# A change to a kernel

A Trainium2 kernel in Tile for eight cores. Each change is traced through the code before it is run; then its result is given, and at the end why.

## The inputs

From the reference program:

~~~python
kernel_name = 'mk_seq_postln_d1_jaxref_r4_fd86f1'
_drawn_inputs = setup_float32
def setup_float32(seed: int=0):
    np.random.seed(seed)
    _w = jnp.asarray
    def _L0_attn_setup():
        import math
        import jax, jax.numpy as jnp
        import numpy as np
        N_HEADS = 16
        D_EMBED = 256
        key = jax.random.key(0)
        ks = jax.random.split(key, 5)
        b, l, d = (2, 512, D_EMBED)
        return {'x': jax.random.normal(ks[0], (b, l, d), dtype=jnp.float32), 'w_in': jax.random.normal(ks[1], (3 * d, d), dtype=jnp.float32) * 0.02, 'b_in': jax.random.normal(ks[2], (3 * d,), dtype=jnp.float32) * 0.02, 'w_out': jax.random.normal(ks[3], (d, d), dtype=jnp.float32) * 0.02, 'b_out': jax.random.normal(ks[4], (d,), dtype=jnp.float32) * 0.02}
    _L0_attn_in = _L0_attn_setup()
    def _L0_ffn_setup():
        import jax, jax.numpy as jnp
        import numpy as np
        N_HEAD = 16
        N_ACTIVE = 4
        D_MODEL = 256
        D_ATTN = 64
        B = 4
        S = 512
        key = jax.random.key(0)
        ks = jax.random.split(key, 6)
        sc = 1.0 / np.sqrt(D_MODEL).astype(np.float32)
        return {'x': jax.random.normal(ks[0], (B, S, D_MODEL), jnp.float32), 'Wq': jax.random.normal(ks[1], (D_MODEL, N_HEAD * D_ATTN), jnp.float32) * sc, 'bq': jnp.zeros((N_HEAD * D_ATTN,), jnp.float32), 'Wk': jax.random.normal(ks[2], (D_MODEL, N_HEAD * D_ATTN), jnp.float32) * sc, 'bk': jnp.zeros((N_HEAD * D_ATTN,), jnp.float32), 'Wv': jax.random.normal(ks[3], (D_MODEL, N_HEAD * D_ATTN), jnp.float32) * sc, 'bv': jnp.zeros((N_HEAD * D_ATTN,), jnp.float32), 'Wr': jax.random.normal(ks[4], (D_MODEL, N_HEAD), jnp.float32) * sc, 'br': jnp.zeros((N_HEAD,), jnp.float32), 'Wo': jax.random.normal(ks[5], (N_ACTIVE * D_ATTN, D_MODEL), jnp.float32) * (1.0 / np.sqrt(N_ACTIVE * D_ATTN).astype(np.float32)), 'bo': jnp.zeros((D_MODEL,), jnp.float32)}
    _L0_ffn_in = _L0_ffn_setup()
    _d = {'L0_attn_x': _L0_attn_in['x'], 'L0_attn_w_in': _L0_attn_in['w_in'], 'L0_attn_b_in': _L0_attn_in['b_in'], 'L0_attn_w_out': _L0_attn_in['w_out'], 'L0_attn_b_out': _L0_attn_in['b_out'], 'L0_ffn_Wq': _L0_ffn_in['Wq'], 'L0_ffn_bq': _L0_ffn_in['bq'], 'L0_ffn_Wk': _L0_ffn_in['Wk'], 'L0_ffn_bk': _L0_ffn_in['bk'], 'L0_ffn_Wv': _L0_ffn_in['Wv'], 'L0_ffn_bv': _L0_ffn_in['bv'], 'L0_ffn_Wr': _L0_ffn_in['Wr'], 'L0_ffn_br': _L0_ffn_in['br'], 'L0_ffn_Wo': _L0_ffn_in['Wo'], 'L0_ffn_bo': _L0_ffn_in['bo']}
    _x0 = _d['L0_attn_x']
    _d['L0_attn_x'] = jax.random.normal(jax.random.fold_in(jax.random.key(0), 1), (4, 2048, 256), dtype=_x0.dtype)
    del _x0
    return _d
def setup_float32(seed=0):
    import zlib
    import numpy as np
    out = dict(_drawn_inputs(seed))
    spreads = {'L0_ffn_bq': (0.0, 0.8),
     'L0_ffn_bk': (0.0, 0.8),
     'L0_ffn_bv': (0.0, 0.1),
     'L0_ffn_br': (0.0, 0.1),
     'L0_ffn_bo': (0.0, 0.1)}
    factors = {'L0_attn_b_in': 5.613}
    for name, (base, spread) in spreads.items():
        noise = np.random.default_rng([zlib.crc32(name.encode()), seed]).standard_normal(out[name].shape)
        drawn = base * np.exp(spread * noise) if base else spread * noise
        out[name] = jnp.asarray(drawn.astype(out[name].dtype))
    for name, factor in factors.items():
        out[name] = (out[name] * factor).astype(out[name].dtype)
    return out
def setup_inputs():
    return {k: jnp.asarray(v).astype(jnp.bfloat16) for k, v in setup_float32(0).items()}
~~~

## The kernel

This version passes the check below.

~~~python
import concourse.bass as bass
import concourse.tile as tile
from concourse import mybir
BF = mybir.dt.bfloat16
F32 = mybir.dt.float32
I32 = mybir.dt.int32
U32 = mybir.dt.uint32
ALU = mybir.AluOpType
ACT = mybir.ActivationFunctionType
EPS = 1e-5
def input_shard_spec():
    return {"L0_attn_x": (("core_a", "core_b"), None, None)}
def kernel(tc, ins, outs):
    nc = tc.nc
    out = outs[0]
    x = ins["L0_attn_x"]
    w_in, b_in = ins["L0_attn_w_in"], ins["L0_attn_b_in"]
    w_out, b_out = ins["L0_attn_w_out"], ins["L0_attn_b_out"]
    Wq, Wk, Wv = ins["L0_ffn_Wq"], ins["L0_ffn_Wk"], ins["L0_ffn_Wv"]
    bq, bv = ins["L0_ffn_bq"], ins["L0_ffn_bv"]
    Wr, br = ins["L0_ffn_Wr"], ins["L0_ffn_br"]
    Wo, bo = ins["L0_ffn_Wo"], ins["L0_ffn_bo"]
    with (
        tc.manual_schedule(engines={mybir.EngineType.PE, mybir.EngineType.Activation, mybir.EngineType.Pool}),
        tc.sbuf_pool(name="const", bufs=1) as cp,
        tc.sbuf_pool(name="work", bufs=3) as wp,
        tc.sbuf_pool(name="pp", bufs=12) as ppool,
    ):
        xT = [cp.tile([128, 2, 512], BF, name=f"xT{g}") for g in range(4)]
        woutT = cp.tile([128, 2, 256], BF, name="woutT")
        wv_sb = cp.tile([128, 2, 256], BF, name="wv_sb")
        wk_sb = cp.tile([128, 2, 1024], BF, name="wk_sb")
        wq_sb = cp.tile([128, 2, 1024], BF, name="wq_sb")
        wvv_sb = cp.tile([128, 2, 1024], BF, name="wvv_sb")
        bir_sb = cp.tile([1, 768], BF, name="bir_sb")
        bout_sb = cp.tile([1, 256], BF, name="bout_sb")
        wr_sb = cp.tile([128, 2, 16], BF, name="wr_sb")
        br_sb = cp.tile([1, 16], BF, name="br_sb")
        bq_sb = cp.tile([128, 16], BF, name="bq_sb")
        bv_sb = cp.tile([128, 1024], BF, name="bv_sb")
        bo_sb = cp.tile([1, 256], BF, name="bo_sb")
        wvin = w_in[:, :].rearrange("(c i t d) f -> i d c t f", c=2, i=8, t=3)
        ones_sb = cp.tile([128, 128], BF, name="ones_sb")
        nc.vector.memset(ones_sb[:], 1.0)
        ident = cp.tile([128, 128], BF, name="ident")
        nc.gpsimd.affine_select(out=ident[:], in_=ones_sb[:], pattern=[[-1, 128]],
                                compare_op=ALU.is_equal, fill=0.0, base=0, channel_multiplier=1)
        nc.sync.dma_start_transpose(out=woutT[:], in_=w_out[:, :])
        nc.scalar.dma_start(out=bir_sb[:], in_=b_in[:].unsqueeze(0))
        for i in range(8):
            eng = nc.scalar if i < 5 else nc.gpsimd
            eng.dma_start(out=wv_sb[i * 16:(i + 1) * 16, :, :], in_=wvin[i, :, :, 2, :])
        for g in range(4):
            nc.sync.dma_start_transpose(out=xT[g][:], in_=x[0, g * 512:(g + 1) * 512, :])
        nc.gpsimd.dma_start(out=bout_sb[:], in_=b_out[:].unsqueeze(0))
        nc.sync.dma_start(out=wk_sb[:], in_=Wk[:, :].rearrange("(c p) f -> p c f", p=128))
        nc.sync.dma_start(out=wq_sb[:], in_=Wq[:, :].rearrange("(c p) f -> p c f", p=128))
        nc.sync.dma_start(out=wvv_sb[:], in_=Wv[:, :].rearrange("(c p) f -> p c f", p=128))
        nc.gpsimd.dma_start(out=wr_sb[:], in_=Wr[:, :].rearrange("(c p) f -> p c f", p=128))
        nc.gpsimd.dma_start(out=br_sb[:], in_=br[:].unsqueeze(0))
        for r in range(2):
            nc.gpsimd.dma_start(out=bq_sb[r * 64:(r + 1) * 64, :],
                                in_=bq[:].rearrange("(h d) -> d h", d=64), allow_slow_non_contiguous=True)
        nc.gpsimd.dma_start(out=bv_sb[:], in_=bv[:].unsqueeze(0).broadcast_to((128, 1024)))
        nc.gpsimd.dma_start(out=bo_sb[:], in_=bo[:].unsqueeze(0))
        zer = cp.tile([128, 512], BF, name="zer")
        nc.vector.memset(zer[:], 0.0)
        mhalf = cp.tile([128, 4], F32, name="mhalf")
        nc.vector.memset(mhalf[:], -0.5)
        brow = cp.tile([128, 256], BF, name="brow")
        nc.vector.memset(brow[:], 0.0)
        one32 = cp.tile([1, 1], F32, name="one32")
        nc.vector.memset(one32[:], 1.0)
        V = [cp.tile([128, 2, 4, 65], BF, name=f"V{i}") for i in range(8)]
        for i in range(8):
            nc.gpsimd.memset(V[i][:, :, :, 64:65], 1.0)
        bip = cp.tile([1, 2, 128], BF, name="bip")
        bvi_sb = cp.tile([128, 2], BF, name="bvi_sb")
        wc = cp.tile([128, 2, 256], BF, name="wc")
        bc32 = cp.tile([1, 256], F32, name="bc32")
        x1 = cp.tile([128, 16, 256], BF, name="x1")
        x1T = cp.tile([128, 2, 2048], BF, name="x1T")
        wr32 = cp.tile([128, 2, 16], F32, name="wr32")
        br32 = cp.tile([1, 16], F32, name="br32")
        xm = cp.tile([128, 2], F32, name="xm")
        v8 = cp.tile([1, 8], F32, name="v8")
        i8 = cp.tile([1, 8], U32, name="i8")
        nc.gpsimd.tensor_copy(wr32[:], wr_sb[:])
        nc.gpsimd.tensor_scalar(br32[:], br_sb[:], 2048.0, None, ALU.mult)
        with tc.psum_pool(name="ps1", bufs=1) as ps1:
            def warm(n):
                w = ps1.tile([128, 512], F32, name="warm")
                for _ in range(n):
                    nc.tensor.matmul(w[:], lhsT=zer[:, 0:128], rhs=zer[:], start=True, stop=True)
            pm = ps1.tile([128, 512], F32, name="pm")
            if True:
                warm(14)
                pwc = ps1.tile([128, 2, 256], F32, name="pwc", tag="y", bufs=3)
                for ic in range(2):
                    nc.tensor.matmul(pwc[:, ic, :], lhsT=wv_sb[:, 0, ic * 128:(ic + 1) * 128], rhs=woutT[:, 0, :],
                                     start=ic == 0, stop=False, skip_group_check=True)
                    nc.tensor.matmul(pwc[:, ic, ic * 128:(ic + 1) * 128], lhsT=ident[:], rhs=ident[:], start=False, stop=False,
                                     skip_group_check=True)
                    nc.tensor.matmul(pwc[:, ic, :], lhsT=wv_sb[:, 1, ic * 128:(ic + 1) * 128], rhs=woutT[:, 1, :],
                                     start=False, stop=True, skip_group_check=True)
                nc.vector.tensor_copy(wc[:, 0], pwc[:, 0])
                nc.scalar.copy(wc[:, 1], pwc[:, 1])
                nc.vector.tensor_copy(bip[:].rearrange("p c (i d) -> p (c i) d", d=16),
                                      bir_sb[:].rearrange("p (h t d) -> p h t d", t=3, d=16)[:, :, 2])
                pbi = ps1.tile([128, 512], F32, name="pbi", tag="px1", bufs=2)
                for c in range(2):
                    nc.tensor.matmul(pbi[:, c:c + 1], lhsT=bip[:, c, :], rhs=ones_sb[0:1, 0:1], start=True, stop=True)
                nc.vector.tensor_copy(bvi_sb[:], pbi[:, 0:2])
                pb = ps1.tile([1, 512], F32, name="pb", tag="px1", bufs=2)
                for c in range(2):
                    nc.tensor.matmul(pb[:, 0:256], lhsT=bvi_sb[:, c:c + 1], rhs=woutT[:, c, :], start=c == 0, stop=c == 1)
                nc.vector.tensor_tensor(bc32[:], pb[:, 0:256], bout_sb[:], ALU.add)
                nc.vector.tensor_copy(brow[0:1, :], bc32[:])
                nc.vector.tensor_tensor(brow[32:33, :], bc32[:], brow[0:1, :], ALU.subtract)
                def s1_tail(u):
                    px1 = ps1.tile([128, 2, 2, 256], BF, name="px1", bufs=2)
                    for j in range(2):
                        t = u * 2 + j
                        for c in range(2):
                            nc.tensor.matmul(pm[:, c:c + 1], lhsT=x1[:, t, c * 128:(c + 1) * 128], rhs=ones_sb[:, 0:1],
                                             start=t == 0 and c == 0, stop=t == 15, skip_group_check=True)
                        for c in range(2):
                            nc.tensor.transpose(px1[:, 0, c, j * 128:(j + 1) * 128], x1[:, t, c * 128:(c + 1) * 128], ident[:])
                    if u % 2 == 0:
                        nc.vector.tensor_copy(x1T[:, :, u * 256:(u + 1) * 256], px1[:, 0])
                    else:
                        nc.scalar.copy(x1T[:, :, u * 256:(u + 1) * 256], px1[:, 0])
                warm(6)
                for u in range(8):
                    y = ps1.tile([128, 2, 256], F32, name="y", bufs=3)
                    nc.tensor.matmul(y[:], lhsT=ones_sb[:], rhs=brow[:].unsqueeze(1).broadcast_to((128, 2, 256)),
                                     start=True, stop=False, skip_group_check=True)
                    for j in range(2):
                        o = u % 2 * 256 + j * 128
                        for c in range(2):
                            nc.tensor.matmul(y[:, j, :], lhsT=xT[u // 2][:, c, o:o + 128], rhs=wc[:, c, :], start=False, stop=c == 1, skip_group_check=True)
                    st = wp.tile([128, 2, 6], F32, name="st")
                    mv = wp.tile([128, 2, 2], F32, name="mv")
                    for j in range(2):
                        nc.vector.bn_stats(st[:, j, :], y[:, j, :])
                    for j in range(2):
                        nc.vector.bn_aggr(mv[:, j, :], st[:, j, :])
                    rstd = wp.tile([128, 2], F32, name="rstd")
                    nc.gpsimd.tensor_scalar(rstd[:], mv[:, :, 1], EPS, None, ALU.add)
                    nc.gpsimd.tensor_tensor(rstd[:], rstd[:], mhalf[:, 0:2], ALU.pow)
                    nmr = wp.tile([128, 2], F32, name="nmr")
                    nc.vector.scalar_tensor_tensor(nmr[:], mv[:, :, 0], -1.0, rstd[:], ALU.mult, ALU.mult)
                    for j in range(2):
                        nc.scalar.activation(x1[:, u * 2 + j, :], y[:, j, :], ACT.Identity, bias=nmr[:, j:j + 1], scale=rstd[:, j:j + 1])
                    if u >= 2:
                        s1_tail(u - 2)
                s1_tail(6)
                s1_tail(7)
                nc.vector.tensor_copy(xm[:], pm[:, 0:2])
                warm(1)
                pl = ps1.tile([1, 512], F32, name="pl", tag="px1", bufs=2)
                nc.tensor.matmul(pl[:, 0:16], lhsT=one32[:], rhs=br32[:], start=True, stop=False)
                for c in range(2):
                    nc.tensor.matmul(pl[:, 0:16], lhsT=xm[:, c:c + 1], rhs=wr32[:, c, :], start=False, stop=c == 1)
                warm(10)
                nc.vector.max(v8[:], pl[:, 0:16])
                nc.vector.max_index(i8[:], v8[:], pl[:, 0:16])
        wqs = cp.tile([128, 2, 256], BF, name="wqs")
        wks = cp.tile([128, 2, 256], BF, name="wks")
        wvs = cp.tile([128, 2, 256], BF, name="wvs")
        bqs = cp.tile([128, 2], F32, name="bqs")
        bvs = cp.tile([128, 256], BF, name="bvs")
        for p in range(2):
            eng, cpy = (nc.vector, nc.vector.tensor_copy) if p == 0 else (nc.scalar, nc.scalar.copy)
            hs = [eng.value_load(i8[0:1, a:a + 1], min_val=0, max_val=15) for a in (2 * p, 2 * p + 1)]
            for w_s, w in ((wks, wk_sb), (wqs, wq_sb)):
                for r in range(2):
                    a = p * 2 + r
                    cpy(w_s[:, :, a * 64:(a + 1) * 64], w[:, :, bass.ds(hs[r] * 64, 64)])
            for r in range(2):
                cpy(bqs[r * 64:(r + 1) * 64, p:p + 1], bq_sb[r * 64:(r + 1) * 64, bass.ds(hs[r], 1)])
        for a in range(4):
            asl = slice(a * 64, (a + 1) * 64)
            hp = nc.gpsimd.value_load(i8[0:1, a:a + 1], min_val=0, max_val=15)
            nc.gpsimd.tensor_copy(wvs[:, :, asl], wvv_sb[:, :, bass.ds(hp * 64, 64)])
            nc.gpsimd.tensor_copy(bvs[:, asl], bv_sb[:, bass.ds(hp * 64, 64)])
        fi = cp.tile([1, 4], F32, name="fi")
        nc.gpsimd.tensor_copy(fi[:], i8[:, 0:4])
        cmpm = cp.tile([1, 4, 4], F32, name="cmpm")
        for a in range(4):
            nc.gpsimd.tensor_scalar(cmpm[:, a, :], fi[:], fi[:, a:a + 1], None, ALU.is_lt)
        rkf = cp.tile([1, 4], F32, name="rkf")
        nc.vector.tensor_reduce(rkf[:], cmpm[:], mybir.AxisListType.X, ALU.add)
        rki = cp.tile([1, 4], I32, name="rki")
        nc.vector.tensor_copy(rki[:], rkf[:])
        wo_sb = cp.tile([128, 2, 256], BF, name="wo_sb")
        for a in range(4):
            p, r = a // 2, a % 2
            rk = nc.sync.value_load(rki[0:1, a:a + 1], min_val=0, max_val=3)
            nc.sync.dma_start(out=wo_sb[r * 64:(r + 1) * 64, p, :], in_=Wo[bass.ds(rk * 64, 64), :])
        half = nc.tensor.snap(nc.tensor.partition_id() % 2 * 1024, min_val=0, max_val=1024)
        QT = [cp.tile([128, 2, 256], BF, name=f"QT{i}") for i in range(4)]
        KT = [cp.tile([128, 2, 512], BF, name=f"KT{i}") for i in range(4)]
        blocks = [[0, 1], [2, 3], [4, 5], [6], [7]]
        steps = [(b, i) for b, ts in enumerate(blocks) for i in range(8 * len(ts))]
        with (
            tc.psum_pool(name="ps", bufs=2, reuse_waits="tile") as ps,
            tc.psum_pool(name="pacc", bufs=1, reuse_waits="tile") as pacc,
        ):
            def proj_k(n, p):
                pk = ps.tile([128, 512], F32, name="pk", tag="aux")
                for c in range(2):
                    nc.tensor.matmul(pk[:], lhsT=wks[:, c, p * 128:(p + 1) * 128], rhs=x1T[:, c, n * 512:(n + 1) * 512],
                                     start=c == 0, stop=c == 1)
                if n == 0:
                    nc.scalar.copy(KT[n][:, p, :], pk[:])
                else:
                    nc.vector.tensor_copy(KT[n][:, p, :], pk[:])
            def proj_q(n):
                pq = ps.tile([128, 2, 256], F32, name="pq", tag="aux")
                for p in range(2):
                    for c in range(2):
                        nc.tensor.matmul(pq[:, p, :], lhsT=wqs[:, c, p * 128:(p + 1) * 128],
                                         rhs=x1T[:, c, bass.ds(half + n * 256, 256)],
                                         start=c == 0, stop=c == 1)
                for p in range(2):
                    nc.vector.tensor_scalar(QT[n][:, p, :], pq[:, p, :], bqs[:, p:p + 1], None, ALU.add)
            def proj_v(n):
                pv = ps.tile([128, 2, 256], F32, name="pv", tag="aux")
                for u in range(2):
                    kt = n * 2 + u
                    for c in range(2):
                        nc.tensor.matmul(pv[:, u, :], lhsT=x1T[:, c, kt * 128:(kt + 1) * 128], rhs=wvs[:, c, :],
                                         start=c == 0, stop=c == 1)
                for u in range(2):
                    nc.vector.tensor_tensor(V[n][:, u, :, 0:64], pv[:, u, :].rearrange("p (h d) -> p h d", h=4),
                                            bvs[:].rearrange("p (h d) -> p h d", h=4), ALU.add)
            Ps, Ss = {}, {}
            def qk(s):
                b, i = steps[s]
                ts = blocks[b]
                n = len(ts)
                S = ps.tile([128, 2, 2, 256], F32, name="S", tag="S")
                for u in range(3 - n):
                    kt = i * (3 - n) + u
                    ksl = slice((kt % 4) * 128, (kt % 4 + 1) * 128)
                    q0 = ts[0] % 2 * 128
                    for p in range(2):
                        for r in range(2):
                            nc.tensor.matmul(S[:, r, p, u * 128 * n:(u + 1) * 128 * n] if n == 1 else S[:, r, p, :],
                                             lhsT=KT[kt // 4][r * 64:(r + 1) * 64, p, ksl],
                                             rhs=QT[ts[0] // 2][r * 64:(r + 1) * 64, p, q0:q0 + 128 * n], start=True, stop=True)
                Ss[s] = S
            def ex(s):
                P = ppool.tile([128, 2, 2, 256], BF, name="P")
                nc.scalar.activation(P[:], Ss.pop(s)[:], ACT.Exp, scale=0.125)
                Ps[s] = P
            accs = {}
            def av(s):
                b, i = steps[s]
                ts = blocks[b]
                n = len(ts)
                P = Ps.pop(s)
                for m in range(2):
                    t, kt = (ts[m], i) if n == 2 else (ts[0], 2 * i + m)
                    if t not in accs:
                        accs[t] = pacc.tile([128, 4, 65], F32, name=f"acc{t}", tag=f"acc{t % 2}")
                    for a in range(4):
                        p, r = a // 2, a % 2
                        nc.tensor.matmul(accs[t][:, a, :], lhsT=P[:, r, p, m * 128:(m + 1) * 128],
                                         rhs=V[kt // 2][:, kt % 2, a, :], start=kt == 0 and a == 0, stop=kt == 15,
                                         skip_group_check=True)
            gats = [cp.tile([128, 8, len(ts), 256], BF, name=f"gat{i}") for i, ts in enumerate(blocks)]
            ov = out[:, :, :].rearrange("b (h t p) f -> p (b h) t f", h=2, t=8)
            with tc.collective(replica_groups=[list(range(8))], shared_outs=[t[:] for t in gats], sems=len(blocks)) as cc:
                def tail_a(b):
                    ts = blocks[b]
                    n = len(ts)
                    rec = wp.tile([128, 2, 4, 1], F32, name="rec")
                    O = wp.tile([128, 2, 4, 64], BF, name="O")
                    for m, t in enumerate(ts):
                        nc.vector.reciprocal(rec[:, m], accs[t][:, :, 64:65])
                        nc.vector.tensor_tensor(O[:, m], accs[t][:, :, 0:64], rec[:, m].broadcast_to((128, 4, 64)), ALU.mult)
                    return O
                def tail_b(b, O):
                    ts = blocks[b]
                    n = len(ts)
                    po = ps.tile([128, 2, 2, 256], BF, name="po", tag="aux")
                    for m in range(n):
                        for c in range(2):
                            nc.tensor.transpose(po[:, 0, m, c * 128:(c + 1) * 128], O[:, m, c * 2:(c + 1) * 2, :].rearrange("p a d -> p (a d)"), ident[:])
                    OT = wp.tile([128, 2, 256], BF, name="OT")
                    nc.vector.tensor_copy(OT[:, 0:n], po[:, 0, 0:n])
                    return OT
                def tail_c(b, OT):
                    ts = blocks[b]
                    n = len(ts)
                    z = ps.tile([128, 2, 256], F32, name="z", tag="aux")
                    for m, t in enumerate(ts):
                        nc.tensor.matmul(z[:, m, :], lhsT=ones_sb[0:1, :], rhs=bo_sb[:], start=m == 0, stop=False, skip_group_check=True)
                        for c in range(2):
                            nc.tensor.matmul(z[:, m, c * 128:(c + 1) * 128],
                                             lhsT=x1T[:, c, bass.ds(half + t * 128, 128)], rhs=ident[:],
                                             start=False, stop=False, skip_group_check=True)
                        for c in range(2):
                            nc.tensor.matmul(z[:, m, :], lhsT=OT[:, m, c * 128:(c + 1) * 128], rhs=wo_sb[:, c, :], start=False, stop=c == 1,
                                             skip_group_check=True)
                    st2 = wp.tile([128, 2, 6], F32, name="st2")
                    mv2 = wp.tile([128, 2, 2], F32, name="mv2")
                    for m in range(n):
                        nc.vector.bn_stats(st2[:, m, :], z[:, m, :])
                    for m in range(n):
                        nc.vector.bn_aggr(mv2[:, m, :], st2[:, m, :])
                    rs2 = wp.tile([128, 2], F32, name="rs2")
                    nc.gpsimd.tensor_scalar(rs2[:, 0:n], mv2[:, 0:n, 1], EPS, None, ALU.add)
                    nc.gpsimd.tensor_tensor(rs2[:, 0:n], rs2[:, 0:n], mhalf[:, 0:n], ALU.pow)
                    snd = wp.tile([128, n, 256], BF, name=f"snd{n}")
                    for m in range(n):
                        nc.vector.tensor_scalar(snd[:, m, :], z[:, m, :], mv2[:, m, 0:1], rs2[:, m:m + 1], ALU.subtract, ALU.mult)
                    gat = gats[b]
                    cc.remote_dma_broadcast_einops(gat[:].rearrange("p r t f -> p r (t f)"), snd[:].rearrange("p t f -> p (t f)"),
                                                   remote_sem=cc.sems[b], repeat="R p f -> S p R f")
                    cc.wait_inc(cc.sems[b], 16, acquire=[gat[:]])
                    for m, t in enumerate(ts):
                        nc.sync.dma_start(out=ov[:, :, t, :], in_=gat[:, :, m, :])
                if True:
                    proj_k(0, 0)
                    proj_q(0)
                    proj_k(0, 1)
                    qk(0)
                    qk(1)
                    kwork = [(max(0, 4 * n + 2 * h - 6), n, h) for n in range(1, 4) for h in range(2)]
                    qwork = [(8 + n, n) for n in range(1, 4)]
                    vdone = 0
                    avn = 0
                    todo = []
                    N = len(steps)
                    for s in range(N):
                        ex(s)
                        budget = 1150
                        while kwork and kwork[0][0] <= s:
                            _, n, h = kwork.pop(0)
                            proj_k(n, h)
                            budget -= 1024
                        for e, f, *args in [w for w in todo if w[0] <= s]:
                            f(*args)
                        todo = [w for w in todo if w[0] > s]
                        while qwork and qwork[0][0] <= s:
                            proj_q(qwork.pop(0)[1])
                            budget -= 1024
                        vready = vdone
                        while budget > 0:
                            ktm = -1
                            if avn < s:
                                b, i = steps[avn]
                                ktm = i if len(blocks[b]) == 2 else 2 * i + 1
                            if vdone < 8 and (vdone * 2 <= ktm or avn >= s or vdone * 2 - 2 <= ktm):
                                proj_v(vdone)
                                vdone += 1
                                budget -= 1024
                                continue
                            if avn >= s or ktm // 2 >= vready:
                                break
                            av(avn)
                            budget -= 520
                            if i == 8 * len(blocks[b]) - 1:
                                O = tail_a(b)
                                def fb(b, O, s):
                                    OT = tail_b(b, O)
                                    todo.append((s + 3, tail_c, b, OT))
                                todo.append((s + 2, fb, b, O, s + 0))
                            avn += 1
                        if s + 2 < N:
                            qk(s + 2)
                    for e, f, *args in list(todo):
                        todo.remove((e, f, *args))
                        f(*args)
                    for e, f, *args in list(todo):
                        f(*args)
                    while avn < N:
                        av(avn)
                        avn += 1
                    tail_c(4, tail_b(4, tail_a(4)))
~~~

## The check

Each version is built for the chip and then run in the instruction-level simulator with its race detector on. The run must end, and the outputs must be finite and agree with the reference within bounds. A version can fail by a data race, a semaphore race, a deadlock, NaN or inf, wrong values, a read of memory that it has not written, or a refusal by the build. The simulator fills memory that was never written with NaN and refuses most reads of bytes that still belong to an earlier tile. Tile gives a tile its slot at its first write; tiles of one tag take their slots in the order in which the code first writes them, while other ready work may be reordered; a deadlock over slots is found when the kernel is built.

## Change 1, to the kernel above

~~~diff
--- before.py
+++ after.py
@@ -24,7 +24,7 @@
         tc.manual_schedule(engines={mybir.EngineType.PE, mybir.EngineType.Activation, mybir.EngineType.Pool}),
         tc.sbuf_pool(name="const", bufs=1) as cp,
         tc.sbuf_pool(name="work", bufs=3) as wp,
-        tc.sbuf_pool(name="pp", bufs=12) as ppool,
+        tc.sbuf_pool(name="pp", bufs=24) as ppool,
     ):
         xT = [cp.tile([128, 2, 512], BF, name=f"xT{g}") for g in range(4)]
         woutT = cp.tile([128, 2, 256], BF, name="woutT")
@@ -95,7 +95,7 @@
             pm = ps1.tile([128, 512], F32, name="pm")
             if True:
                 warm(14)
-                pwc = ps1.tile([128, 2, 256], F32, name="pwc", tag="y", bufs=3)
+                pwc = ps1.tile([128, 2, 256], F32, name="pwc", tag="y", bufs=4)
                 for ic in range(2):
                     nc.tensor.matmul(pwc[:, ic, :], lhsT=wv_sb[:, 0, ic * 128:(ic + 1) * 128], rhs=woutT[:, 0, :],
                                      start=ic == 0, stop=False, skip_group_check=True)
@@ -132,7 +132,7 @@
                         nc.scalar.copy(x1T[:, :, u * 256:(u + 1) * 256], px1[:, 0])
                 warm(6)
                 for u in range(8):
-                    y = ps1.tile([128, 2, 256], F32, name="y", bufs=3)
+                    y = ps1.tile([128, 2, 256], F32, name="y", bufs=4)
                     nc.tensor.matmul(y[:], lhsT=ones_sb[:], rhs=brow[:].unsqueeze(1).broadcast_to((128, 2, 256)),
                                      start=True, stop=False, skip_group_check=True)
                     for j in range(2):
@@ -146,23 +146,23 @@
                     for j in range(2):
                         nc.vector.bn_aggr(mv[:, j, :], st[:, j, :])
                     rstd = wp.tile([128, 2], F32, name="rstd")
-                    nc.gpsimd.tensor_scalar(rstd[:], mv[:, :, 1], EPS, None, ALU.add)
-                    nc.gpsimd.tensor_tensor(rstd[:], rstd[:], mhalf[:, 0:2], ALU.pow)
+                    nc.gpsimd.scalar_tensor_tensor(rstd[:], mv[:, :, 1], EPS, mhalf[:, 0:2], ALU.add, ALU.pow)
                     nmr = wp.tile([128, 2], F32, name="nmr")
-                    nc.vector.scalar_tensor_tensor(nmr[:], mv[:, :, 0], -1.0, rstd[:], ALU.mult, ALU.mult)
+                    nc.gpsimd.scalar_tensor_tensor(nmr[:], mv[:, :, 0], -1.0, rstd[:], ALU.mult, ALU.mult)
                     for j in range(2):
                         nc.scalar.activation(x1[:, u * 2 + j, :], y[:, j, :], ACT.Identity, bias=nmr[:, j:j + 1], scale=rstd[:, j:j + 1])
+                    if u in (1, 2):
+                        warm(5)
                     if u >= 2:
                         s1_tail(u - 2)
                 s1_tail(6)
                 s1_tail(7)
                 nc.vector.tensor_copy(xm[:], pm[:, 0:2])
-                warm(1)
                 pl = ps1.tile([1, 512], F32, name="pl", tag="px1", bufs=2)
                 nc.tensor.matmul(pl[:, 0:16], lhsT=one32[:], rhs=br32[:], start=True, stop=False)
                 for c in range(2):
                     nc.tensor.matmul(pl[:, 0:16], lhsT=xm[:, c:c + 1], rhs=wr32[:, c, :], start=False, stop=c == 1)
-                warm(10)
+                warm(8)
                 nc.vector.max(v8[:], pl[:, 0:16])
                 nc.vector.max_index(i8[:], v8[:], pl[:, 0:16])
         wqs = cp.tile([128, 2, 256], BF, name="wqs")
@@ -170,20 +170,28 @@
         wvs = cp.tile([128, 2, 256], BF, name="wvs")
         bqs = cp.tile([128, 2], F32, name="bqs")
         bvs = cp.tile([128, 256], BF, name="bvs")
-        for p in range(2):
-            eng, cpy = (nc.vector, nc.vector.tensor_copy) if p == 0 else (nc.scalar, nc.scalar.copy)
-            hs = [eng.value_load(i8[0:1, a:a + 1], min_val=0, max_val=15) for a in (2 * p, 2 * p + 1)]
-            for w_s, w in ((wks, wk_sb), (wqs, wq_sb)):
-                for r in range(2):
-                    a = p * 2 + r
-                    cpy(w_s[:, :, a * 64:(a + 1) * 64], w[:, :, bass.ds(hs[r] * 64, 64)])
-            for r in range(2):
-                cpy(bqs[r * 64:(r + 1) * 64, p:p + 1], bq_sb[r * 64:(r + 1) * 64, bass.ds(hs[r], 1)])
-        for a in range(4):
-            asl = slice(a * 64, (a + 1) * 64)
-            hp = nc.gpsimd.value_load(i8[0:1, a:a + 1], min_val=0, max_val=15)
-            nc.gpsimd.tensor_copy(wvs[:, :, asl], wvv_sb[:, :, bass.ds(hp * 64, 64)])
-            nc.gpsimd.tensor_copy(bvs[:, asl], bv_sb[:, bass.ds(hp * 64, 64)])
+        def heads(engine):
+            return nc.values_load_multi_w_load_instructions(
+                i8[0:1, 0:4], engines=[engine], min_val=0, max_val=15,
+                skip_runtime_bounds_check_because="max_index over 16 logits returns 0..15")[1]
+        def pick(cpy, dst, src, a, h):
+            cpy(dst[:, :, a * 64:(a + 1) * 64], src[:, :, bass.ds(h * 64, 64)])
+        hv = heads(mybir.EngineType.DVE)
+        ha = heads(mybir.EngineType.Activation)
+        for a in (0, 1, 2, 3):
+            pick(nc.vector.tensor_copy, wks, wk_sb, a, hv[a])
+        for a in (0, 1):
+            pick(nc.scalar.copy, wqs, wq_sb, a, ha[a])
+        for a in (2, 3):
+            pick(nc.vector.tensor_copy, wqs, wq_sb, a, hv[a])
+        for a in range(4):
+            p, r = a // 2, a % 2
+            nc.scalar.copy(bqs[r * 64:(r + 1) * 64, p:p + 1], bq_sb[r * 64:(r + 1) * 64, bass.ds(ha[a], 1)])
+        hp = heads(mybir.EngineType.Pool)
+        for a in range(4):
+            pick(nc.gpsimd.tensor_copy, wvs, wvv_sb, a, hp[a])
+        for a in range(4):
+            nc.gpsimd.tensor_copy(bvs[:, a * 64:(a + 1) * 64], bv_sb[:, bass.ds(hp[a] * 64, 64)])
         fi = cp.tile([1, 4], F32, name="fi")
         nc.gpsimd.tensor_copy(fi[:], i8[:, 0:4])
         cmpm = cp.tile([1, 4, 4], F32, name="cmpm")
@@ -312,8 +320,7 @@
                     for m in range(n):
                         nc.vector.bn_aggr(mv2[:, m, :], st2[:, m, :])
                     rs2 = wp.tile([128, 2], F32, name="rs2")
-                    nc.gpsimd.tensor_scalar(rs2[:, 0:n], mv2[:, 0:n, 1], EPS, None, ALU.add)
-                    nc.gpsimd.tensor_tensor(rs2[:, 0:n], rs2[:, 0:n], mhalf[:, 0:n], ALU.pow)
+                    nc.gpsimd.scalar_tensor_tensor(rs2[:, 0:n], mv2[:, 0:n, 1], EPS, mhalf[:, 0:n], ALU.add, ALU.pow)
                     snd = wp.tile([128, n, 256], BF, name=f"snd{n}")
                     for m in range(n):
                         nc.vector.tensor_scalar(snd[:, m, :], z[:, m, :], mv2[:, m, 0:1], rs2[:, m:m + 1], ALU.subtract, ALU.mult)
@@ -334,41 +341,44 @@
                     vdone = 0
                     avn = 0
                     todo = []
+                    credit = 0
+                    hold = 0
                     N = len(steps)
                     for s in range(N):
                         ex(s)
-                        budget = 1150
+                        credit += 1080
                         while kwork and kwork[0][0] <= s:
                             _, n, h = kwork.pop(0)
                             proj_k(n, h)
-                            budget -= 1024
+                            credit -= 1024
                         for e, f, *args in [w for w in todo if w[0] <= s]:
                             f(*args)
                         todo = [w for w in todo if w[0] > s]
                         while qwork and qwork[0][0] <= s:
                             proj_q(qwork.pop(0)[1])
-                            budget -= 1024
+                            credit -= 1024
                         vready = vdone
-                        while budget > 0:
+                        while credit > 0:
                             ktm = -1
-                            if avn < s:
+                            if avn < s and s >= hold:
                                 b, i = steps[avn]
                                 ktm = i if len(blocks[b]) == 2 else 2 * i + 1
-                            if vdone < 8 and (vdone * 2 <= ktm or avn >= s or vdone * 2 - 2 <= ktm):
+                            if vdone < 8 and (vdone * 2 <= ktm or avn >= s or s < hold or vdone * 2 - 2 <= ktm):
                                 proj_v(vdone)
                                 vdone += 1
-                                budget -= 1024
+                                credit -= 1024
                                 continue
-                            if avn >= s or ktm // 2 >= vready:
+                            if avn >= s or s < hold or ktm // 2 >= vready:
                                 break
                             av(avn)
-                            budget -= 520
+                            credit -= 520
                             if i == 8 * len(blocks[b]) - 1:
                                 O = tail_a(b)
                                 def fb(b, O, s):
                                     OT = tail_b(b, O)
                                     todo.append((s + 3, tail_c, b, OT))
-                                todo.append((s + 2, fb, b, O, s + 0))
+                                todo.append((s + 3, fb, b, O, s + 3))
+                                hold = s + 2
                             avn += 1
                         if s + 2 < N:
                             qk(s + 2)
~~~

### Trace

1. The diff in order.
 - `pp` goes from 12 to 24 buffers (SBUF tag `P`).
 - Tag `y` in `ps1` goes from 3 to 4 buffers (PSUM banks).
 - `rstd` becomes one Pool `scalar_tensor_tensor`, and `nmr` moves from Vector to Pool.
 - `warm(5)` is added at u = 1 and 2, `warm(1)` goes, and `warm(10)` becomes `warm(8)`.
 - Head indices are loaded four at a time for DVE, Activation and Pool; the copies into `wks`, `wqs`, `bqs`, `wvs`, `bvs` are dealt out anew.
 - `rs2` is fused.
 - The per-step `budget` becomes a running `credit`, with `hold`, and the tail delays move.

2. PSUM in `ps1`. `warm` is 512 fp32 = 2 KiB, one bank. `pm` takes one. `y` is 2*256*4 = 2 KiB, times 4 = four banks. `px1` is 2*2*256*2 = 2 KiB, times 2 = two; `pbi`, `pb` and `pl` share that tag. The sum is 1+1+4+2 = 8, exactly the eight banks the Trainium skill gives. The later pools are unchanged: `S` 2 x 2, `aux` 2, `acc0` and `acc1` 1 each, again 8.

3. SBUF. A `P` tile is 2048 bytes per partition, so `pp` grows from 24 to 48 KiB. The large others: `gats` 32 KiB, `xT`, `x1`, `x1T`, `KT` 8 each, three FFN weights 12, `V` about 8.1, `QT` 4, and the selected weights, biases, constants and work tiles some 28 KiB. The total is near 160 KiB, far below the roughly 208 KiB usable.

4. Fused statistics. `scalar_tensor_tensor(rstd, mv[:, :, 1], EPS, mhalf[:, 0:2], ALU.add, ALU.pow)` gives (var + EPS) to the power -0.5, the same as the two removed lines. Shapes are [128,2] throughout; for `rs2` they are [128,n]. All operands are SBUF fp32, so Pool touches no PSUM. The same method ran on Vector before, and Pool already ran `ALU.pow`. `nmr` is (mean * -1) * rstd as before. Does Pool reading `rstd` straight after writing it race? Tile tracks that tile's write and read and emits the wait, and each core reads only its own partitions.

5. Extra warming. Each `warm` call makes a tile of one slot written only by PE and never read. PE is in `manual_schedule`, so the calls follow one another and the next write depends only on PE's own earlier matmuls. The calls at u = 1, 2 sit after `y(u)` matmuls and before `s1_tail`, depending on nothing from another engine. Removing `warm(1)` takes no data with it: `pl` reads `xm`, whose writer Vector copy remains.

6. Four `y` slots: `pwc` takes one, u = 0..2 the other three, u = 3 reuses that of `pwc`, whose readers are the two `wc` copies. These precede every `y` matmul by data anyway. A cycle is not formed: u = 4 waits for the activation of u = 0, which needs Pool's `nmr(0)` and Vector's `mv(0)`, all written earlier.

7. Head selection. For a = 0..3 `wks` columns a*64..a*64+63 are written by Vector. `wqs` a = 0,1 is written by Scalar and a = 2,3 by Vector. `bqs` a: rows r*64, column p, by Scalar with `ha[a]`. `wvs` and `bvs` by Pool with `hp[a]`. Every column has one writer, before `proj_k`, `proj_q` or `proj_v`. Each index list is used on the engine it was loaded for. The loads read `i8[0:1, 0:4]`, written by `max_index`; indices 0..15 times 64 plus 64 stay within 1024. The body of `values_load_multi_w_load_instructions` is not printed; the call asks for one engine and takes element `[1]`.

8. Run the new loop by hand, since ACT and PE are in fixed order and a late `av` could starve `P`.
 - s=0: 1080 minus two `proj_k` = -968. s=1: 112, `proj_v(0)`, -912. s=2: `proj_k`, -856. s=3: 224, `proj_v(1)`, -800. s=4: `proj_k`, -744. s=5: 336, `av(0)`, -184.
 - s=6: `proj_k`, -128. s=7: `av(1)`, then `proj_v(2)`, -592. s=8: `proj_k`, -536. s=9..11: three `proj_q`, ending -368. s=12: 712, `av(2)`, `av(3)`, -328.
 - `ex(12)` was written when avn = 2, so steps 2..12 hold 11 tiles.
 - s=13 `proj_v(3)`; s=14 av 4,5; s=15 `proj_v(4)`; s=16 av 6,7; s=17 `proj_v(5)`; s=18 av 8,9; s=19 `proj_v(6)` and av 10; s=20 av 11 and `proj_v(7)`; s=21 av 12; s=22 av 13,14; s=23 av 15.
 The greatest live count is 11 (s=12, 16, 18), under 24. The starvation question closes.

9. Producers before consumers. `KT[2]` is complete at s=4, `qk(8)` is written at s=6; `KT[3]` at s=8, `qk(12)` at s=10. `QT[1]` at s=9, `qk(16)` at s=14. `ktm // 2 >= vready` bars an `av` whose V was made in the same step; at s=19 av 10 needs V[5], and vready is 6. vdone reaches 8 at s=20.

10. Tails. At s=23 `tail_a(0)` runs and `hold = 25`. At s=24 nothing runs. At s=25 credit is 2352 and av 16..20 run. `fb` runs at 26 with its s = 26 and appends `tail_c` at 29; the filter `w[0] > s` keeps it. av catches up at s=30, credit then grows, but `avn >= s` breaks.
 Block 1 ends at s=32, hold 34, tail at 35 and 38. Block 2: av 47 at s=48, hold 50, 51 and 54. Block 3: av 55 at s=56, hold 58, tail at 59 and 62.
 Could a block's tail be lost because its last `av` falls to the final `while avn < N`? Block 3's is at s=56, inside the loop. Step 63 cannot run inside because `avn < s` needs s > 63; it follows, then `tail_c(4, ...)`. All five collectives appear once, in order 0..4.

11. Deadlock order. At s the PE list is `av(s-1)` then `qk(s+2)`: `av(s-1)` needs `ex(s-1)`, `qk(s+2)` needs the `S` slot that `ex(s)` frees, and `ex(s)` needs `S` from `qk(s)`, earlier. Block 1's first `av` at s=25 needs the `acc0` slot freed by `tail_a(0)`, written at 23. `aux` tiles: `po` is drained by a Vector copy; `z` by `snd`, which needs Pool's `rs2` of the same tail. No edge points to later PE work.

12. Weighing. No fault follows from the printed lines. The riskiest new access is the register loads of `i8`, with fused Pool arithmetic next; Tile's tracking of `i8` from `max_index` orders the former, and SBUF operands close the latter. For the schedule, the live count of 11 against `bufs=24` closes the deadlock question. The forecast is a pass, with the unseen load helper and the Pool form of the fused instruction as what remains.

Verdict before the run: it passes the check (chance of passing: 83 in 100).

### Result

The version was refused by the build.

~~~text
ValueError: I-245: Engine Pool is invalid for TensorScalarPtr instruction. Must be DVE. A scalar_tensor_tensor runs only on the Vector engine (DVE), and the compiler refuses the program. Use nc.vector.scalar_tensor_tensor
~~~

## Trying a fix

The message says that a `TensorScalarPtr` instruction, the form a `scalar_tensor_tensor` takes, was given to Pool and may run only on DVE. Change 1 set this off by turning `rstd` and `rs2` into one `nc.gpsimd.scalar_tensor_tensor` each, and by moving the one for `nmr` from `nc.vector` to `nc.gpsimd`. Those three calls share the slip; which one the build met first is not shown. Pool's earlier use of `ALU.pow` was in a `tensor_tensor`, so it supported only the operation. A repair has to supply the same values in instructions that the engine takes. `tensor_scalar` followed by `tensor_tensor` already built on Pool. Using that pair at all three places keeps the whole chain, `nmr` included, on Pool as intended, and avoids `ALU.pow` on Vector, which no printed version has built.

~~~diff
--- before.py
+++ after.py
@@ -147,7 +147,9 @@
                         nc.vector.bn_aggr(mv[:, j, :], st[:, j, :])
                     rstd = wp.tile([128, 2], F32, name="rstd")
-                    nc.gpsimd.scalar_tensor_tensor(rstd[:], mv[:, :, 1], EPS, mhalf[:, 0:2], ALU.add, ALU.pow)
+                    nc.gpsimd.tensor_scalar(rstd[:], mv[:, :, 1], EPS, None, ALU.add)
+                    nc.gpsimd.tensor_tensor(rstd[:], rstd[:], mhalf[:, 0:2], ALU.pow)
                     nmr = wp.tile([128, 2], F32, name="nmr")
-                    nc.gpsimd.scalar_tensor_tensor(nmr[:], mv[:, :, 0], -1.0, rstd[:], ALU.mult, ALU.mult)
+                    nc.gpsimd.tensor_scalar(nmr[:], mv[:, :, 0], -1.0, None, ALU.mult)
+                    nc.gpsimd.tensor_tensor(nmr[:], nmr[:], rstd[:], ALU.mult)
                     for j in range(2):
                         nc.scalar.activation(x1[:, u * 2 + j, :], y[:, j, :], ACT.Identity, bias=nmr[:, j:j + 1], scale=rstd[:, j:j + 1])
@@ -321,5 +323,6 @@
                         nc.vector.bn_aggr(mv2[:, m, :], st2[:, m, :])
                     rs2 = wp.tile([128, 2], F32, name="rs2")
-                    nc.gpsimd.scalar_tensor_tensor(rs2[:, 0:n], mv2[:, 0:n, 1], EPS, mhalf[:, 0:n], ALU.add, ALU.pow)
+                    nc.gpsimd.tensor_scalar(rs2[:, 0:n], mv2[:, 0:n, 1], EPS, None, ALU.add)
+                    nc.gpsimd.tensor_tensor(rs2[:, 0:n], rs2[:, 0:n], mhalf[:, 0:n], ALU.pow)
                     snd = wp.tile([128, n, 256], BF, name=f"snd{n}")
                     for m in range(n):
~~~

No `scalar_tensor_tensor` remains in the kernel, so the refusal cannot recur. The `nmr` pair is new, but its operands are SBUF fp32 of shape [128,2] and its forms match those of `rstd`; the values are unchanged and no tile or slot is added. The main risk is a second fault that the refusal hid, above all in the unprinted load helper, or in the `credit` schedule with its 24 `P` slots. The traced counts favour a pass. Chance of passing: 85 in 100.

The patched version passed the check.

The pass confirms that the build accepts the split statistics on Pool and that the hidden second fault feared in the forecast did not show. No run tested the three replacements singly, and the patched version was not run on a chip. The patch cures the fault but gives up the fusion; `nmr` stays on Pool as two calls. It could instead return to the single Vector `scalar_tensor_tensor` of the passing kernel.

## Why change 1 failed

The rule is that an engine must accept the instruction itself: `scalar_tensor_tensor` belongs to Vector alone, and the build refuses it elsewhere. The message itself states this. Shapes, dtypes and memories play no part. Before the change these lines were protected because Pool computed `rstd` and `rs2` with plain `tensor_scalar` and `tensor_tensor` calls, and the only fused call, for `nmr`, was issued from `nc.vector`.

On a chip. The build refuses this version, so no program exists and nothing reaches a chip.

The trace in hindsight. Step 4 went wrong. It looked at the right lines and noted that "The same method ran on Vector before, and Pool already ran `ALU.pow`", and offered nothing else to show that Pool accepts the fused form. The first shows only that Vector does; the second concerns an ALU operation inside `tensor_tensor`, not this instruction.

The printed code gave a warning: it had no `scalar_tensor_tensor` on Pool, which did the same kind of arithmetic in two plain calls. Step 12 named the Pool form as a remainder but still forecast a pass. It also said that SBUF operands close the question of the fused Pool arithmetic, which is false: where the operands lie does not settle whether the engine accepts the instruction. The other remainder, the unseen load helper, stood unchanged in the patched version, which passed.

Step 8 has a slip: s=14 also reaches 11 live tiles (avn = 4, tiles 4 to 14), which its list of s=12, 16 and 18 omits. The margin under 24 is unaffected.

Step 6 also says too much when it has the `wc` copies precede every `y` matmul by data: the first `y` matmul of u = 0 reads only `ones_sb` and `brow`. Its conclusion for u = 3 holds, because PE reaches that matmul only after the u = 0 matmuls that read `wc`.

Step 11 is too simple where it says "At s the PE list is `av(s-1)` then `qk(s+2)`". By step 8 the `av` calls lag behind: s=12 writes `av(2)` and `av(3)`. Its conclusion on the order holds, because `avn < s` keeps every `av` written at s at index s-1 or lower, so the `ex` that it needs was written earlier.

To carry over. When a change moves or fuses arithmetic onto another engine, check that the engine accepts that instruction itself; its running the same ALU operation in another instruction is no evidence, and `scalar_tensor_tensor` is accepted on Vector only.
